# Deformable attention layer followed by a directional-pooling convolution block, in fp32

A Trainium2 kernel in raw Bass, and a series of changes to it. Each change is traced through the code, then its result is given.

Five engine streams run side by side and are ordered only by semaphores. The first layer walks five chunks of image columns: the tensor engine computes offset convolutions into PSUM banks, the scalar and vector engines turn them into sampling weights and apply them to shifted copies of the values, and a projection plus the input gives `x1`. The second layer normalises `x1`, runs two biased branch convolutions whose results `pools` scans as reversed running maxima, and adds a pooled convolution, a skip path and a last convolution. Each normalisation `s` of the second layer passes through `mv`: the vector engine raises `stats_in` to `s + 1`, `group_mean` averages over groups by matmul and raises `stats_ps` to `s + 1`, and `pair_variance` reads the result from columns 256 on of a PSUM bank. Banks are reused between stages, so every reuse by another engine needs a wait in between.

## The inputs

The reference program's inputs, by name, type and shape:

~~~text
x: float32 [8, 64, 16, 16]
L0_conv_Wq: float32 [64, 64]
L0_conv_Wk: float32 [64, 64]
L0_conv_Wv: float32 [64, 64]
L0_conv_off_w: float32 [144, 64, 3, 3]
L0_conv_off_b: float32 [144]
L0_conv_attn_w: float32 [72, 64, 3, 3]
L0_conv_attn_b: float32 [72]
L0_conv_Wo: float32 [64, 64]
L1_conv_p1_w: float32 [32, 64, 3, 3]
L1_conv_p1_b: float32 [32]
L1_conv_p2_w: float32 [32, 64, 3, 3]
L1_conv_p2_b: float32 [32]
L1_conv_p_w: float32 [64, 32, 3, 3]
L1_conv_p_gn_g: float32 [64]
L1_conv_p_gn_b: float32 [64]
L1_conv_c1_w: float32 [64, 64, 1, 1]
L1_conv_gn1_g: float32 [64]
L1_conv_gn1_b: float32 [64]
L1_conv_c2_w: float32 [64, 64, 3, 3]
L1_conv_c2_b: float32 [64]
~~~

## The kernel

This version passes the check below. Parts that the changes do not touch are left out, as marked.

~~~python
from contextlib import ExitStack
import numpy as np
import concourse.bass as bass
from concourse import mybir
ALU = mybir.AluOpType
ACT = mybir.ActivationFunctionType
F32 = mybir.dt.float32
F32R = mybir.dt.float32r
I32 = mybir.dt.int32
AX_X = mybir.AxisListType.X
N, C, H, W = 8, 64, 16, 16
HEADS, KS = 8, 3
K2 = KS * KS
HD = C // HEADS
CD = 32
P = 128
HALF = N // 2
DUO = 2
HW = H * W
PW = W + 2
NCH = 3 * K2 * HEADS
KHW = K2 * HEADS * W
EPS = 1e-5
LO_ROW = 32
STEP = 0.5 * (W - 1) * (2.0 / W)
CHUNKS = ((0, 2), (2, 4), (6, 4), (10, 4), (14, 2))
NC = len(CHUNKS)
XM = 4
CKM = K2 * XM * HEADS
CXM = XM * HEADS
CVM = XM * C
CONV_BANKS = ((1,), (0, 1), (0, 1), (0, 1), (0,))
WIN = 2
ND = 2 * WIN + 1
PADX = W - 1
VW = W + 2 * PADX
FULL = 2 * (W - 1) + 1
DX = [1, 2, 2, 2, 1]
ROWS = (2, 1, 3, 0, 4)
CELL0 = {2: 0, 1: 5, 3: 10, 0: 15, 4: 18}
CELLS = 21
GROUPS = ((0, 8, 2), (8, 15, 3), (15, 18, 4))
OWN_ROW = 4
APPLY = (4, 2, 1, 3, 0)
RANGES = ((0, 5), (5, 9), (9, PW))
BEFORE = (0, 1, 2, 0, 0)
BETWEEN = (3, 2, 2, 0, 0)
WARM_LOAD, WARM_START, WARM_CHUNK = 14, 18, (0, 0, 0, 16, 10)
WARM_IN = (4, 2)
PARTS = 3
G0, G_IN, G_C1, G_P, NORMS = 0, 1, 3, 4, 6
C_GT = 0
C_GB = C_GT + 2 * P
C_GD = C_GB + P
C_RAMP = C_GD + P
C_ID = C_RAMP + 2 * W - 1
NCONST = C_ID + P
def shape_constants():
    c = np.zeros((P, NCONST), np.float32)
    i = np.arange(P)
    c[i, C_ID + i] = 1
    same_group = (i[:, None] % C) // 2 == (i[None, :] % C) // 2
    c[:, C_GB:C_GB + P] = 0.5 * (same_group & (i[:, None] // C == i[None, :] // C))
    c[:, C_GD:C_GD + P] = c[:, C_GB:C_GB + P] * np.where(i[:, None] == i[None, :], 1, -1)
    for half in range(2):
        c[:, C_GT + half * P:C_GT + (half + 1) * P] = 0.5 * (same_group & (i[:, None] // C == half))
    c[:, C_RAMP:C_RAMP + 2 * W - 1] = np.arange(1 - W, W)
    return c
def build(nc, x, consts, w_off, w_v, off_bias, w_o, w12, b12, wp, wc1, wc2, vecs, out):
    with ExitStack() as ctx:
        def sb(name, shape, dt=F32):
            return ctx.enter_context(nc.sbuf_tensor(name, shape, dt))
        def sem(name):
            return ctx.enter_context(nc.semaphore(name))
# ... lines 75 to 114 left out
        vec_s = sb("vec_s", [P, 5])
        b12_s = sb("b12_s", [P, C])
        bn = sb("bn", [P, NORMS, HALF, 6])
        mv = sb("mv", [P, NORMS, HALF, 2])
# ... lines 119 to 125 left out
        with ExitStack() as conv_scope:
            def conv_sb(name, shape, dt=F32R):
                return conv_scope.enter_context(nc.sbuf_tensor(name, shape, dt))
# ... lines 129 to 145 left out
        psum = ctx.enter_context(nc.psum_tensor("bank", [P, 8, 512], F32))
# ... lines 147 to 217 left out
        far_ts = sem("far_ts")
        far_y = sem("far_y")
        far_added = sem("far_added")
        v_dram = nc.dram_tensor("v_rows", [P + 2 * (H - 1) * N, W * C], F32, kind="Internal").ap()
        block = ctx.enter_context(nc.Block())
        x_d = x.rearrange("n c h w -> n c (h w)")
        out_d = out.rearrange("(a n) c h w -> n a c (h w)", a=2)
        lo, hi = slice(0, C), slice(C, P)
        def inner(tile, n0, n, part=slice(0, P)):
            return tile[part, n0:n0 + n, 1:H + 1, 1:W + 1]
        def rows_cols(ap):
            return ap.rearrange("p (y x) -> p y x", x=W)
        def norm_cols(s):
            return HALF if s == G_C1 else DUO
        def pair_stats(s):
            b = {G_IN: 2, G_IN + 1: 7, G_C1: 2, G_P: 0, G_P + 1: 4}[s]
            return bank[b][:, HW:HW + 3 * norm_cols(s)]
        def cell_blocks(c, g):
            q0, q1, _ = GROUPS[g]
            cols = (q1 - q0) * CHUNKS[c][1] * HEADS
            n = -(-cols // P)
            return n, cols // n, 2 * g, bank[(2, 3, 2)[g]]
        def cells_ps(c, i):
            cx = CHUNKS[c][1] * HEADS
            if CELL0[i] >= GROUPS[-1][0]:
                return bank[3][:, 2 * P:2 * P + 3 * cx]
            return cell_bank[:, CELL0[i] * cx:(CELL0[i] + 5) * cx]
        R12_BANK, C1_BANK, P_BANK, OUT_BANK = (0, 4), (2, 6), (0, 4), (2, 6)
        def pair_banks(b):
            return psum[:, b:b + 2, 0:HW]
        @block.sync
        def _(sp):
            sp.dma_start(x_b[lo, :, :], x_d[0:HALF].rearrange("n c p -> c n p")).then_inc(ld_x[0], 16)
            sp.dma_start(cst[:, 0:C_GB], consts[:, 0:C_GB]).then_inc(ld_gt, 16)
            sp.dma_start(w_raw[lo], w_off).then_inc(ld_w0[1], 16)
            sp.wait_ge(bias_zero, 1)
            for row in (0, LO_ROW):
                sp.dma_start(bias_s[row:row + 1, :], off_bias).then_inc(ld_w0[2], 16)
            for rows in (lo, hi):
                sp.dma_start(w_v_s[rows, :], w_v).then_inc(ld_w0[0], 16)
            sp.dma_start(w_o_s[:, :], w_o).then_inc(ld_w0[3], 16)
            sp.dma_start(cst[:, C_GB:], consts[:, C_GB:]).then_inc(ld_cst, 16)
            sp.dma_start(vec_s[:, :], vecs).then_inc(ld_vec, 16)
            sp.wait_ge(bias_zero, 2)
            for row in (0, C):
                for b in range(2):
                    sp.dma_start(b12_s[row:row + 1, b * CD:(b + 1) * CD],
                                 b12[b * C:b * C + CD].rearrange("c o -> o c")).then_inc(ld_vec, 16)
            sp.wait_ge(v_ready, 1)
            for i in (4, 1, 3, 0):
                d = (i - WIN) * N
                dst, src = (slice(0, P - d), slice(d, P)) if d > 0 else (slice(-d, P), slice(0, P + d))
                sp.dma_start(v[dst, i, WIN:WIN + W, :], v[src, WIN, WIN:WIN + W, :]).then_inc(v_moved[i], 16)
            for rows in (lo, hi):
                for b in range(2):
                    sp.dma_start(w12_s[rows, :, b * CD:(b + 1) * CD], w12[b]).then_inc(ld_w12, 16)
                sp.dma_start(wc1_s[rows, :], wc1).then_inc(ld_c, 16)
                sp.dma_start(wc2_s[rows, :, :], wc2).then_inc(ld_c, 16)
            sp.wait_ge(wp_zero, 1)
            for half in range(2):
                for k in range(2):
                    rows = slice(half * C + k * CD, half * C + (k + 1) * CD)
                    sp.dma_start(wp_s[rows, :, k, :], wp).then_inc(ld_wp, 16)
            sp.wait_ge(flag_sb, 1)
            count = sp.value_load(vcount[0:1, 0:1], min_val=0, max_val=2 * NC * P)
            with sp.If(count > 0):
# ... lines 284 to 291 left out
                with sp.Fori(0, FULL) as k:
                    sp.wait_ge(far_row_done, k + 1)
                    sp.dma_start(vfar[:, PADX:PADX + W, :].rearrange("p x c -> p (x c)"),
                                 v_dram[bass.ds(k * N, P), :]).then_inc(far_v, 16)
            for n in range(HALF):
                sp.wait_ge(res_ready, n + 1)
                sp.dma_start(out_d[n, 0], res[lo, n, :]).then_inc(stored, 16)
                if n < DUO:
                    sp.dma_start(out_d[n, 1], res[hi, n, :]).then_inc(stored, 16)
            sp.wait_ge(stored, 2 * 16 * HALF)
        @block.gpsimd
        def _(pool):
            nc.gpsimd.memset(ones[:, :], 1.0).then_inc(zeroed, 1)
            nc.gpsimd.memset(bias_s[:, :], 0.0).then_inc(bias_zero, 1)
            nc.gpsimd.memset(b12_s[:, :], 0.0).then_inc(bias_zero, 1)
            nc.gpsimd.memset(half_pow[:, :], -0.5)
            nc.gpsimd.memset(eps_t[:, :, 0], 0.0)
# ... lines 309 to 316 left out
            def rstd(s, cols):
                pool.wait_ge(var_ready, s + 1)
                nc.gpsimd.tensor_tensor(ab[:, s, 2, 0:cols], ab[:, s, 1, 0:cols], half_pow[:, 0:cols],
                                        ALU.pow).then_inc(rstd_ready, 1)
            rstd(G0, N)
            pool.wait_ge(rstd_ready, 1)
            pool.wait_ge(w_high, 3)
            row = slice(LO_ROW, LO_ROW + 1)
            nc.gpsimd.tensor_tensor(bias_r[row, :], bias_s[row, :], bias_r[row, :].bitcast(F32),
                                    ALU.subtract).then_inc(w_split, 1)
            pool.wait_ge(w_split, 2)
# ... lines 328 to 337 left out
        DVE_IMAGES = 6
        def image_parts(n):
            rows = (lo, hi)[n // HALF]
            return (g_t[:, 1:W + 1, 1:H + 1, n].rearrange("p x y -> p y x"), rows_cols(x_b[rows, n % HALF, :]),
                    ab[rows, G0, 2, n:n + 1], ab[rows, G0, 3, n:n + 1])
        @block.scalar
        def _(act):
            act.dma_start(x_b[hi, :, :], x_d[HALF:N].rearrange("n c p -> c n p")).then_inc(ld_x[1], 16)
            act.dma_start(w_raw[hi], w_off).then_inc(ld_w0[1], 16)
            act.wait_ge(zeroed, 1)
            nc.scalar.activation(warm[:, :], ones[:, :], ACT.Sigmoid)
            act.wait_ge(ld_w0[1], 32)
            act.wait_ge(zeroed, 2)
            nc.scalar.activation(w_pair[hi, 0::2, :], w_raw[hi, 1::KS, :], ACT.Copy).then_inc(w_high, 1)
            nc.scalar.activation(w_cross[:, :, :], w_raw, ACT.Copy).then_inc(w_high, 1)
            act.wait_ge(g_zero, 1)
            act.wait_ge(norm_ready, 1)
            for n in range(DVE_IMAGES, N):
                to, image, scale, shift = image_parts(n)
                nc.scalar.activation(to, image, ACT.Identity, bias=shift, scale=scale).then_inc(g_ready, 1)
            def copy_high(r):
                act.wait_ge(g_high, r + 1)
                xa, xb = RANGES[r]
                xl = max(xa, 1)
                nc.scalar.activation(g_pair[hi, xl - 1:xb - 1], g_pair[lo, xl:xb], ACT.Copy)
                nc.scalar.activation(g_cross[hi, xa:xb], g_pair[lo, xa:xb], ACT.Copy).then_inc(g_copied, 1)
            act.wait_ge(ld_w0[2], 32)
            nc.scalar.activation(bias_r[:, :], bias_s[:, :], ACT.Copy).then_inc(w_high, 1)
            copy_high(0)
            copy_high(1)
            def copy_values():
                act.wait_ge(v_zero, 1)
                act.wait_ge(v_ps, 1)
                for b in range(4):
                    last = nc.scalar.activation(v[:, WIN, WIN + 4 * b:WIN + 4 * (b + 1), :],
                                                bank[4 + b][:, :].rearrange("p (x q) -> p x q", q=P)[:, :, 0:C],
                                                ACT.Copy)
                last.then_inc(v_ready, 1)
            def copy_offsets(c):
                x0 = CHUNKS[c][0]
                act.wait_ge(off_ps, c + 1)
                if c == 0:
                    for j in range(2):
# ... lines 381 to 389 left out
            def distances(c, d0, d1):
                x0, w = CHUNKS[c]
                ck = K2 * w * HEADS
                xs = slice(x0, x0 + w)
                act.wait_ge(u_ready, c + 1)
                if d0 == 0:
                    nc.scalar.activation(mod[:, :, xs, :], u[:, 2 * K2:, xs, :], ACT.Sigmoid).then_inc(mod_ready, 1)
                    if c >= 2:
                        act.wait_ge(hat_used, c - 1)
                for d in range(d0, d1):
                    nc.scalar.activation(
                        hat[:, c % 2, d, 0:2 * ck].rearrange("p (k x h) -> p k x h", x=w, h=HEADS),
                        u[:, 0:2 * K2, xs, :], ACT.Abs, bias=float(WIN - d), scale=STEP).then_inc(dist_done, 1)
            def hats(c):
                ck = K2 * CHUNKS[c][1] * HEADS
                act.wait_ge(dist_done, ND * (c + 1))
                nc.scalar.activation(beyond[:, 0:2 * ck], hat[:, c % 2, WIN, 0:2 * ck], ACT.Relu, bias=-float(WIN),
                                     accum_out=vfar_sum[:, c:c + 1]).then_inc(far_test, 1)
                act.wait_ge(far_test, c + 1)
                nc.scalar.activation(hat[:, c % 2, :, 0:2 * ck], hat[:, c % 2, :, 0:2 * ck], ACT.Relu, bias=1.0,
                                     scale=-1.0).then_inc(hat_ready, 1)
            def copy_sums(c, g):
                n, size, b0, bank_ps = cell_blocks(c, g)
                act.wait_ge(tap_ps, len(GROUPS) * c + g + 1)
                if c:
                    act.wait_ge(cell_ps, len(GROUPS) * (c - 1) + g + 1)
                nc.scalar.activation(cell_t[0:size, b0:b0 + n, :],
                                     bank_ps[0:size, 0:n * P].rearrange("p (b q) -> p b q", q=P),
                                     ACT.Copy).then_inc(cell_ts, 1)
            def evacuate(c):
                x0, w = CHUNKS[c]
                act.wait_ge(part_used, ND * (c + 1))
                nc.scalar.activation(comb_t[:, x0 // 2:(x0 + w) // 2, :],
                                     comb_bank[:, 0:w * C].rearrange("p (j q) -> p j q", q=P),
                                     ACT.Copy).then_inc(comb_ts, 1)
# ... lines 425 to 444 left out
                    copy_offsets(c + 2)
            evacuate(NC - 1)
            def affine_c(g):
                act.wait_ge(norm_ready, 2)
                for r in range(2):
                    n = DUO * g + r
                    nc.scalar.activation(c_aff[:, n, :], pair_banks(C1_BANK[g])[:, r], ACT.Identity,
                                         bias=ab[:, G_C1, 3, n:n + 1],
                                         scale=ab[:, G_C1, 2, n:n + 1]).then_inc(caff_ready, 1)
            def second_input(g):
                n = DUO * g
                act.wait_ge(pre_ready, n + 1)
                act.wait_ge(norm_ready, g + 3)
                nc.scalar.activation(inner(g2, n, 1)[:, 0], rows_cols(pre[:, n, :]), ACT.Relu,
                                     bias=ab[:, G_P + g, 3, 0:1]).then_inc(g2_ready, 1)
            act.wait_ge(ld_vec, 80)
            act.wait_ge(x1_ready, 1)
            nc.scalar.activation(x1_b, x1[:, :, :], ACT.Identity, bias=vec_s[:, 4:5]).then_inc(x1_b_ready, 1)
            affine_c(0)
            second_input(0)
            affine_c(1)
            second_input(1)
            for n in range(DUO, HALF):
                act.wait_ge(res_ready, n + 1)
                act.dma_start(out_d[n, 1], res[hi, n, :]).then_inc(stored, 16)
        @block.vector
        def _(ve):
            steps = [0]
            def tick(ins):
                steps[0] += 1
                ins.then_inc(step, 1)
                return steps[0]
            def link(ins):
                ve.wait_ge(step, tick(ins))
            def norm_stats(s, views):
                cols = len(views)
                for n, view in enumerate(views):
                    last = nc.vector.bn_stats(bn[:, s, n, :], view)
                link(last)
                norm_totals(s, cols)
            def norm_totals(s, cols):
                for n in range(cols):
                    last = nc.vector.bn_aggr(mv[:, s, n, :], bn[:, s, n, :])
                if s == G0:
                    link(last)
                    link(nc.vector.tensor_tensor(sq[:, s, 0:cols], mv[:, s, 0:cols, 0], mv[:, s, 0:cols, 0], ALU.mult))
                    last = nc.vector.tensor_tensor(mv[:, s, 0:cols, 1], mv[:, s, 0:cols, 1], sq[:, s, 0:cols], ALU.add)
                last.then_inc(stats_in, 1)
            def variance(s, cols, stat):
                ve.wait_ge(stats_ps, s + 1)
                link(nc.vector.tensor_copy(ab[:, s, 0:2, 0:cols], stat.rearrange("p (n t) -> p t n", t=2)))
                link(nc.vector.tensor_tensor(sq[:, s, 0:cols], ab[:, s, 0, 0:cols], ab[:, s, 0, 0:cols], ALU.mult))
                nc.vector.scalar_tensor_tensor(ab[:, s, 1, 0:cols], ab[:, s, 1, 0:cols], EPS, sq[:, s, 0:cols],
                                               ALU.add, ALU.subtract).then_inc(var_ready, 1)
            def pair_variance(s):
                ve.wait_ge(stats_ps, s + 1)
                cols = norm_cols(s)
                means = pair_stats(s)[:, 0:2 * cols].rearrange("p (n t) -> p t n", t=2)
                apart = pair_stats(s)[:, 2 * cols:]
                for j in range(cols):
                    last = nc.vector.tensor_scalar(ab[:, s, 1, j:j + 1], apart[:, j:j + 1], apart[:, j:j + 1],
                                                   means[:, 1, j:j + 1], ALU.mult, ALU.add)
                last.then_inc(var_ready, 1)
                link(nc.vector.tensor_copy(ab[:, s, 0, 0:cols], means[:, 0]))
            def affine(s, cols, gamma=None, beta=None, extra=None):
                ve.wait_ge(rstd_ready, s + 1)
                scale, shift = ab[:, s, 2, 0:cols], ab[:, s, 3, 0:cols]
                if gamma is not None:
                    link(nc.vector.tensor_scalar(scale, scale, gamma, None, ALU.mult))
                ins = nc.vector.scalar_tensor_tensor(shift, ab[:, s, 0, 0:cols], -1.0, scale, ALU.mult, ALU.mult)
                if beta is not None:
                    link(ins)
                    ins = nc.vector.tensor_scalar(shift, shift, beta, extra, ALU.add, ALU.add)
                ins.then_inc(norm_ready, 1)
            def far_displacements():
                def wait(n):
                    ve.wait_ge(far, n)
                def run(base, steps):
                    for j, ins in enumerate(steps):
                        ins().then_inc(far, 1)
                        wait(base + j + 1)
                    ve.sem_inc(far_runs, 1)
                    return base + len(steps)
# ... lines 528 to 530 left out
                def hat_steps(a, src, i):
                    t = fdist[:, a]
                    ramp = cst[:, bass.ds(C_RAMP + i, 1)]
                    return [lambda: nc.vector.tensor_copy(fmove[:, :], ramp),
                            lambda: nc.vector.tensor_scalar(t, src, STEP, fmove[:, 0:1], ALU.mult, ALU.subtract),
                            lambda: nc.vector.scalar_tensor_tensor(t, t, -1.0, t, ALU.mult, ALU.min),
                            lambda: nc.vector.tensor_scalar(t, t, 1.0, 0.0, ALU.add, ALU.max)]
                def row_steps(i):
                    return hat_steps(1, uy, i) + [
                        lambda: nc.vector.tensor_tensor(fdist[:, 1], fdist[:, 1], m, ALU.mult)]
                def cell_steps(i):
                    return hat_steps(0, ux, i) + [
                        lambda: nc.vector.tensor_tensor(fprod, fdist[:, 0], fdist[:, 1], ALU.mult),
                        lambda: nc.vector.tensor_reduce(fcell[:, :], fprod.rearrange("p k q -> p q k"),
                                                        AX_X, ALU.add),
                        lambda: nc.vector.tensor_tensor(
                            fpart.rearrange("p x (h e) -> p (x h) e", e=HD),
                            vfar[:, bass.ds(i, W), :].rearrange("p x (h e) -> p (x h) e", e=HD),
                            fcell[:, :].unsqueeze(2).to_broadcast([P, W * HEADS, HD]), ALU.mult),
                        lambda: nc.vector.tensor_tensor(far_sum, far_sum, fpart, ALU.add)]
                ROW, CELL = 5, 8
# ... lines 552 to 572 left out
            def add_input(par, j0, j1):
                def columns(t):
                    return t[:, :, :].rearrange("p n (y j a) -> p a j y n", a=2, j=W // 2)[:, par, j0:j1]
                return nc.vector.tensor_tensor(columns(x1), y0_banks[par][:, :].rearrange(
                    "p (j y n) -> p j y n", y=H, n=HALF)[:, j0:j1], columns(x_b), ALU.add)
            def residual(c):
                x0, w = CHUNKS[c]
                ve.wait_ge(y0_ps, c + 1)
                for par in range(2):
                    last = add_input(par, x0 // 2, (x0 + w) // 2)
                return last
# ... lines 584 to 614 left out
            def chunk(c):
# ... lines 616 to 619 left out
                def product(i):
                    nd, d0, q0 = 2 * DX[i] + 1, WIN - DX[i], CELL0[i]
                    return nc.vector.tensor_tensor(
                        prod[:, 0:K2 * CELLS * cx].rearrange("p (k q s) -> p q k s", k=K2, s=cx)[:, q0:q0 + nd],
                        hat[:, c % 2, d0:d0 + nd, 0:ck].rearrange("p d (k s) -> p d k s", s=cx),
                        wy[:, i:i + 1, 0:ck].rearrange("p d (k s) -> p d k s", s=cx).to_broadcast([P, nd, K2, cx]),
                        ALU.mult)
                def apply(i):
# ... lines 628 to 645 left out
                    v0 = v[:, i, xa:xa + w, :]
                    moved = bass.AP(v0.tensor, v0.offset, [v0.ap[0], [C, nd], [HD, cx], [1, HD]])
                    nc.vector.tensor_tensor(part[:, n % PARTS, 0:nd, 0:cv].rearrange("p d (q e) -> p d q e", e=HD),
                                            moved, weights.unsqueeze(3).to_broadcast([P, nd, cx, HD]),
# ... lines 650 to 683 left out
            def window_test():
                ve.wait_ge(far_test, NC)
                nc.vector.tensor_scalar(vflag[:, 0, :], vmin[:, :], 0.0, None, ALU.is_le)
                nc.vector.tensor_scalar(vflag[:, 1, :], vfar_sum[:, :], 0.0, None, ALU.is_gt).then_inc(flag_in, 1)
# ... lines 688 to 696 left out
            def x1_stats(g):
                norm_stats(G_IN + g, [x1[:, DUO * g + j, :] for j in range(DUO)])
            def first_input(g):
                s = G_IN + g
                ve.wait_ge(rstd_ready, s + 1)
                for j in range(DUO):
                    n = DUO * g + j
                    nc.vector.tensor_scalar(inner(g1, n, 1)[:, 0], rows_cols(x1[:, n, :]), ab[:, s, 0, j:j + 1],
                                            ab[:, s, 2, j:j + 1], ALU.subtract, ALU.mult).then_inc(g1_ready, 1)
            ve.wait_ge(x1_ready, 1)
            x1_stats(0)
            pair_variance(G_IN)
            x1_stats(1)
            ve.wait_ge(borders, 1)
            first_input(0)
            pair_variance(G_IN + 1)
            first_input(1)
            ve.wait_ge(ld_vec, 80)
            nc.vector.tensor_scalar(neg_b[:, :], vec_s[:, 4:5], -1.0, None, ALU.mult).then_inc(neg_ready, 1)
            def c1_stats(g):
                ve.wait_ge(c_ps, g + 1)
                for r in range(2):
                    last = nc.vector.bn_stats(bn[:, G_C1, DUO * g + r, :], pair_banks(C1_BANK[g])[:, r])
                return last
            def reverse(ap):
                n = ap.ap[-1][1]
                return bass.AP(ap.tensor, ap.offset + n - 1, [ap.ap[0], [-1, n]])
            def pools(g):
                ve.wait_ge(r12_ps, g + 1)
                both = pair_banks(R12_BANK[g])
                for b, rows in ((0, lo), (1, hi)):
                    for r, to in enumerate((lo, hi)):
                        nc.vector.tensor_tensor_scan(reverse(maxima[to, g, b]), reverse(keep[rows, :]),
                                                     reverse(both[rows, r]), 0.0, ALU.mult,
                                                     ALU.max).then_inc(scanned, 1)
                ve.wait_ge(scanned, 4 * (g + 1))
                nc.vector.tensor_tensor(pooled[:, g, 1:H + 1, 1:W + 1],
                                        maxima[:, g, 0].rearrange("p (x y) -> p y x", y=H),
                                        rows_cols(maxima[:, g, 1]), ALU.add).then_inc(pooled_ready, 1)
            def p_stats(g):
                ve.wait_ge(p_ps, g + 1)
                norm_stats(G_P + g, [pair_banks(P_BANK[g])[:, r] for r in range(2)])
            def both_branches(g):
                s = G_P + g
                ve.wait_ge(rstd_ready, s + 1)
                scale = ab[:, s, 2, 0:DUO]
                link(nc.vector.tensor_scalar(scale, scale, vec_s[:, 0:1], None, ALU.mult))
                for r in range(2):
                    n = DUO * g + r
                    ve.wait_ge(caff_ready, n + 1)
                    nc.vector.scalar_tensor_tensor(pre[:, n, :], pair_banks(P_BANK[g])[:, r], ab[:, s, 2, r:r + 1],
                                                   c_aff[:, n, :], ALU.mult, ALU.add).then_inc(pre_ready, 1)
                    if r == 0:
                        nc.vector.scalar_tensor_tensor(ab[:, s, 3, 0:DUO], ab[:, s, 0, 0:DUO], -1.0, scale, ALU.mult,
                                                       ALU.mult).then_inc(norm_ready, 1)
                ve.wait_ge(norm_ready, g + 3)
# ... lines 753 to 755 left out
            def results(g):
                ve.wait_ge(o_ps, g + 1)
                for k in range(DUO):
                    n = DUO * g + k
                    nc.vector.scalar_tensor_tensor(res[:, n, :], pair_banks(OUT_BANK[g])[:, k], neg_b[:, 0:1],
                                                   x1_b[:, n, :], ALU.max, ALU.add).then_inc(res_ready, 1)
# ... lines 762 to 764 left out
            link(c1_stats(1))
            norm_totals(G_C1, HALF)
            p_stats(0)
            pair_variance(G_C1)
            pair_variance(G_P)
            affine(G_C1, HALF, vec_s[:, 2:3], vec_s[:, 3:4], vec_s[:, 1:2])
            both_branches(0)
            p_stats(1)
            pair_variance(G_P + 1)
            both_branches(1)
            ve.wait_ge(neg_ready, 1)
            ve.wait_ge(x1_b_ready, 1)
            results(0)
            results(1)
        @block.tensor
        def _(pe):
            ident = cst[:, C_ID:C_ID + P]
            def group_means(s, cols, out_ap, mats):
                pe.wait_ge(stats_in, s + 1)
                for i, m in enumerate(mats):
                    last = nc.tensor.matmul(out_ap[:, 2 * cols * i:2 * cols * (i + 1)], cst[:, m:m + P],
                                            mv[:, s, 0:cols, :].rearrange("p n t -> p (n t)"), start=True, stop=True)
                last.then_inc(stats_ps, 1)
            def group_mean(s):
                stat, cols = pair_stats(s), norm_cols(s)
                if s != G_IN:
                    pe.wait_ge(stats_in, s + 1)
                for half, rows in enumerate((lo, hi)):
                    nc.tensor.matmul(stat[rows, 0:2 * cols], cst[rows, C_GB + half * C:C_GB + (half + 1) * C],
                                     eps_t[rows, 0:cols, :].rearrange("p n t -> p (n t)"), start=True, stop=False)
                if s == G_IN:
                    pe.wait_ge(stats_in, s + 1)
                for half, rows in enumerate((lo, hi)):
                    nc.tensor.matmul(stat[rows, 0:2 * cols], cst[rows, C_GB + half * C:C_GB + (half + 1) * C],
                                     mv[rows, s, 0:cols, :].rearrange("p n t -> p (n t)"), start=False, stop=True)
                for half, rows in enumerate((lo, hi)):
                    last = nc.tensor.matmul(stat[rows, 2 * cols:], cst[rows, C_GD + half * C:C_GD + (half + 1) * C],
                                            mv[rows, s, 0:cols, 0], start=True, stop=True)
                last.then_inc(stats_ps, 1)
            def keep_warm(n, ps):
                for _ in range(n):
                    nc.tensor.matmul(ps.rearrange("p (a q) -> p a q", q=P), ones_r[:, :],
                                     ones_r[:, :].unsqueeze(1).to_broadcast([P, 4, P]), start=True, stop=True)
            pe.wait_ge(zeroed, 2)
            keep_warm(WARM_LOAD, bank[0][:, :])
            pe.wait_ge(ld_gt, 16)
            group_means(G0, HALF, bank[7], (C_GT, C_GT + P))
            keep_warm(WARM_START, bank[0][:, :])
            def values():
                pe.wait_ge(w_pair_ready, 3)
                for ready in (g_low, g_copied):
                    pe.wait_ge(ready, len(RANGES))
                for x in range(W):
                    for src, w in ((g_pair, w_v_pair), (g_cross, w_v_cross)):
                        last = nc.tensor.matmul(bank[4 + x // 4][:, (x % 4) * P:(x % 4 + 1) * P].rearrange(
                            "p (a c) -> p a c", c=C), src[:, x + 1, 1:H + 1, :].rearrange("p y n -> p (y n)"),
                            w[:, :].unsqueeze(1).to_broadcast([P, 2, C]), start=(src is g_pair),
                            stop=(src is g_cross))
                last.then_inc(v_ps, 1)
            def column_ps(c, j):
                if c == 0:
                    return bank[1 + j][:, j * NCH:(j + 1) * NCH]
                return bank[CONV_BANKS[c][j // 2]][:, (j % 2) * NCH:(j % 2 + 1) * NCH]
            def pair_taps(c, j):
                x = CHUNKS[c][0] + j
                if j == 0:
                    last_column = min(sum(CHUNKS[c]) + 2, PW - 1)
                    ranges = 1 + sum(xb <= last_column for _, xb in RANGES)
                    for ready in (g_low, g_copied):
                        pe.wait_ge(ready, ranges)
                if c and j == (2 if c == 1 else 0):
                    pe.wait_ge(u_ready, c)
                for t in range(2 * KS):
                    ky, single = t // 2, t % 2
                    nc.tensor.matmul(column_ps(c, j), g_pair[:, x + 2 * single, ky:ky + H, :].rearrange("p y n -> p (y n)"),
                                     w_pair[:, t, :], start=(t == 0), stop=False)
            def cross_taps(c, j):
                x = CHUNKS[c][0] + j
                for t in range(K2):
                    ky, kx = t // KS, t % KS
                    nc.tensor.matmul(column_ps(c, j), g_cross[:, x + kx, ky:ky + H, :].rearrange("p y n -> p (y n)"),
                                     w_cross[:, t, :], start=False, stop=False)
                last = nc.tensor.matmul(column_ps(c, j), ones_r[:, :], bias_r[:, :], start=False, stop=True)
                if j == CHUNKS[c][1] - 1:
                    last.then_inc(off_ps, 1)
            def conv_column(c, j):
                pair_taps(c, j)
                cross_taps(c, j)
            def tap_sum(c, g):
                q0, _, rows = GROUPS[g]
                n, size, _, out_ps = cell_blocks(c, g)
                cx = CHUNKS[c][1] * HEADS
                pe.wait_ge(prod_ready, (len(ROWS) - 1) * c + rows)
                for b in range(n):
                    for t in range(K2):
                        at = (t * CELLS + q0) * cx + b * size
                        last = nc.tensor.matmul(out_ps[0:size, b * P:(b + 1) * P], prod[:, at:at + size], ident,
                                                start=(b == 0 and t == 0), stop=(b == n - 1 and t == K2 - 1),
                                                is_transpose=True)
                last.then_inc(tap_ps, 1)
            def cells_back(c, g):
                q0, q1, _ = GROUPS[g]
                n, size, b0, _ = cell_blocks(c, g)
                cx = CHUNKS[c][1] * HEADS
                pe.wait_ge(cell_ts, len(GROUPS) * c + g + 1)
                out_ps = cells_ps(c, 0) if g == len(GROUPS) - 1 else cell_bank[:, q0 * cx:q1 * cx]
                for b in range(n):
                    last = nc.tensor.transpose(out_ps[:, b * size:(b + 1) * size], cell_t[0:size, b0 + b, :],
                                               cst[0:size, C_ID:C_ID + size])
                last.then_inc(cell_ps, 1)
# ... lines 875 to 886 left out
            def project(out_banks, src, j0, j1, done):
                for par in range(2):
                    rows = slice(par * C, (par + 1) * C)
                    for half in range(2):
                        last = nc.tensor.matmul(
                            out_banks[par][half * C:(half + 1) * C, j0 * C:j1 * C], w_o_s[rows, :],
                            src[rows, j0:j1, :].rearrange("p j (y n) -> p j y n", n=N)[
                                :, :, :, half * HALF:(half + 1) * HALF], start=True, stop=True)
                last.then_inc(done, 1)
            def y0(c):
                x0, w = CHUNKS[c]
                pe.wait_ge(comb_ts, c + 1)
                project(y0_banks, comb_t, x0 // 2, (x0 + w) // 2, y0_ps)
# ... lines 900 to 916 left out
            for c in range(NC):
# ... lines 918 to 930 left out
                if c == NC - 1:
                    pe.wait_ge(flag_in, 1)
                    nc.tensor.matmul(bank[1][0:1, 0:2 * NC], ones[:, :],
                                     vflag[:, :, :].rearrange("p a c -> p (a c)"), start=True,
                                     stop=True).then_inc(flag_ps, 1)
# ... lines 936 to 943 left out
            with pe.If(count > 0):
                pe.wait_ge(far_ts, 1)
                for j in range(W // 2):
                    last = nc.tensor.transpose(bank[j // 4][:, (j % 4) * P:(j % 4 + 1) * P],
                                               far_sum[:, 2 * j:2 * j + 2, :].rearrange("p x c -> p (x c)"), ident)
                last.then_inc(far_tp, 1)
                pe.wait_ge(far_ts, 2)
                project(y0_banks, far_t, 0, W // 2, far_y)
            def branch_bias(g):
                for r, rows in enumerate((lo, hi)):
                    for b in range(2):
                        for k in range(2):
                            cols = slice(b * C + k * CD, b * C + (k + 1) * CD)
                            nc.tensor.matmul(bank[R12_BANK[g] + r][cols, 0:HW], b12_s[rows, b * CD:(b + 1) * CD],
                                             ones[rows, :].to_broadcast([C, HW]), start=True, stop=False)
            keep_warm(WARM_IN[0], bank[3][:, :])
            group_mean(G_IN)
            pe.wait_ge(ld_vec, 80)
            for g in range(2):
                branch_bias(g)
            keep_warm(WARM_IN[1], bank[3][:, :])
            group_mean(G_IN + 1)
            def image(ap):
                return ap.rearrange("p (y x) -> p y x", x=W)
            def window(tile, rows, n, t):
                ky, kx = t // KS, t % KS
                return tile[rows, n, ky:ky + H, kx:kx + W]
            def transposed(tile, rows, n, t):
                return window(tile, rows, n, t).rearrange("p y x -> p x y")
            def branch_conv(g):
                for t in range(K2):
                    for r, rows in enumerate((lo, hi)):
                        for b in range(2):
                            for k in range(2):
                                cols = slice(b * C + k * CD, b * C + (k + 1) * CD)
                                last = nc.tensor.matmul(image(bank[R12_BANK[g] + r][cols, 0:HW]),
                                                        w12_s[rows, t, b * CD:(b + 1) * CD],
                                                        (transposed, window)[b](g1, rows, DUO * g + k, t),
                                                        start=False, stop=(t == K2 - 1))
                last.then_inc(r12_ps, 1)
            def skip_conv(g):
                for r, rows in enumerate((lo, hi)):
                    for k in range(2):
                        last = nc.tensor.matmul(image(bank[C1_BANK[g] + r][k * C:(k + 1) * C, 0:HW]), wc1_s[rows, :],
                                                window(g1, rows, DUO * g + k, K2 // 2), start=True, stop=True)
                last.then_inc(c_ps, 1)
            def pool_conv(g, between):
                pe.wait_ge(pooled_ready, g + 1)
                for t in range(K2):
                    if t in between:
                        group_mean(between[t])
                    for r, rows in enumerate((lo, hi)):
                        for k in range(2):
                            last = nc.tensor.matmul(image(bank[P_BANK[g] + r][k * C:(k + 1) * C, 0:HW]),
                                                    wp_s[rows, t, k, :], window(pooled, rows, g, t),
                                                    start=(t == 0), stop=(t == K2 - 1))
                last.then_inc(p_ps, 1)
            def out_conv(g, between):
                pe.wait_ge(g2_ready, g + 1)
                pe.wait_ge(g2_half, g + 1)
                for t in range(K2):
                    if t in between:
                        group_mean(between[t])
                    for k, rows in enumerate((lo, hi)):
                        for r in range(2):
                            last = nc.tensor.matmul(image(bank[OUT_BANK[g] + k][r * C:(r + 1) * C, 0:HW]),
                                                    wc2_s[rows, t, :], window(g2, rows, DUO * g + r, t),
                                                    start=(t == 0), stop=(t == K2 - 1))
                last.then_inc(o_ps, 1)
# ... lines 1013 to 1015 left out
            for g in range(2):
                pe.wait_ge(g1_ready, DUO * (g + 1))
                branch_conv(g)
                skip_conv(g)
            pool_conv(0, {})
            pool_conv(1, {0: G_C1, 3: G_P})
            out_conv(0, {3: G_P + 1})
            out_conv(1, {})
_LAYOUT = ("x", "consts", "w_off", "w_v", "off_bias", "w_o", "w12", "b12", "wp", "wc1", "wc2", "vecs")
def kernel(**inputs):
    import numpy as _np
    import concourse.bacc as _bacc
    from concourse import mybir as _mybir
    from concourse.bass_utils import run_bass_kernel_spmd as _run
    a = {k: _np.asarray(v) for k, v in inputs.items()}
    l0 = {k[8:]: v for k, v in a.items() if k.startswith("L0_conv_")}
    l1 = {k[8:]: v for k, v in a.items() if k.startswith("L1_conv_")}
    def by_tap(off, attn):
        off = off.reshape((HEADS, K2, 2) + off.shape[1:])
        attn = attn.reshape((1, HEADS, K2) + attn.shape[1:])
        both = _np.concatenate([_np.moveaxis(off, 2, 0), attn])
        return _np.swapaxes(both, 1, 2).reshape((NCH,) + attn.shape[3:])
    w = by_tap(l0["off_w"], l0["attn_w"]).transpose(1, 2, 3, 0)
    w_off = w.reshape(C, K2, NCH)
    taps = lambda t: t.transpose(1, 2, 3, 0).reshape(t.shape[1], K2, t.shape[0])
    twice = lambda t: _np.concatenate([t, t])
    arrays = {
        "x": a["x"], "consts": shape_constants(), "w_off": w_off, "w_v": l0["Wv"].T,
        "off_bias": by_tap(l0["off_b"], l0["attn_b"]).reshape(1, NCH),
        "w_o": twice(l0["Wo"].T),
        "w12": _np.stack([taps(l1["p1_w"]), taps(l1["p2_w"])]),
        "b12": _np.concatenate([twice(l1["p1_b"]), twice(l1["p2_b"])]).reshape(P, 1),
        "wp": taps(l1["p_w"]), "wc1": l1["c1_w"][:, :, 0, 0].T, "wc2": taps(l1["c2_w"]),
        "vecs": _np.stack([twice(l1[k]) for k in ("p_gn_g", "p_gn_b", "gn1_g", "gn1_b", "c2_b")], 1),
    }
    nc = _bacc.Bacc("TRN2", target_bir_lowering=False, num_devices=1)
    feed, args = {}, []
    for name in _LAYOUT:
        t = _np.ascontiguousarray(arrays[name])
        feed[f"in_{name}"] = t
        args.append(nc.dram_tensor(f"in_{name}", t.shape, _mybir.dt.from_np(t.dtype), kind="ExternalInput").ap())
    args.append(nc.dram_tensor("out_0", (N, C, H, W), F32, kind="ExternalOutput").ap())
    build(nc, *args)
    return _run(nc, [feed], core_ids=[0]).results[0]["out_0"]
~~~

## The check

Each version is built for the chip and then run in the instruction-level simulator with its race detector on. The run must end, and the outputs must be finite and agree with the reference within bounds. A version can fail by a data race (a PSUM bank conflict among them), a semaphore race, a deadlock, NaN or inf, wrong values, a read of memory that it has not written, or a refusal by the build. The simulator fills memory that was never written with NaN and refuses most reads of bytes that still belong to an earlier tile.

## Change 1, to the kernel above

~~~diff
--- before.py
+++ after.py
@@ -260,9 +260,7 @@
             sp.dma_start(vec_s[:, :], vecs).then_inc(ld_vec, 16)
             sp.wait_ge(bias_zero, 2)
             for row in (0, C):
-                for b in range(2):
-                    sp.dma_start(b12_s[row:row + 1, b * CD:(b + 1) * CD],
-                                 b12[b * C:b * C + CD].rearrange("c o -> o c")).then_inc(ld_vec, 16)
+                sp.dma_start(b12_s[row:row + 1, :], b12).then_inc(ld_vec, 16)
             sp.wait_ge(v_ready, 1)
             for i in (4, 1, 3, 0):
                 d = (i - WIN) * N
@@ -457,7 +455,7 @@
                 act.wait_ge(norm_ready, g + 3)
                 nc.scalar.activation(inner(g2, n, 1)[:, 0], rows_cols(pre[:, n, :]), ACT.Relu,
                                      bias=ab[:, G_P + g, 3, 0:1]).then_inc(g2_ready, 1)
-            act.wait_ge(ld_vec, 80)
+            act.wait_ge(ld_vec, 48)
             act.wait_ge(x1_ready, 1)
             nc.scalar.activation(x1_b, x1[:, :, :], ACT.Identity, bias=vec_s[:, 4:5]).then_inc(x1_b_ready, 1)
             affine_c(0)
@@ -711,7 +709,7 @@
             first_input(0)
             pair_variance(G_IN + 1)
             first_input(1)
-            ve.wait_ge(ld_vec, 80)
+            ve.wait_ge(ld_vec, 48)
             nc.vector.tensor_scalar(neg_b[:, :], vec_s[:, 4:5], -1.0, None, ALU.mult).then_inc(neg_ready, 1)
             def c1_stats(g):
                 ve.wait_ge(c_ps, g + 1)
@@ -719,8 +717,9 @@
                     last = nc.vector.bn_stats(bn[:, G_C1, DUO * g + r, :], pair_banks(C1_BANK[g])[:, r])
                 return last
             def reverse(ap):
-                n = ap.ap[-1][1]
-                return bass.AP(ap.tensor, ap.offset + n - 1, [ap.ap[0], [-1, n]])
+                dims = list(ap.ap)
+                end = sum(st * (n - 1) for st, n in dims[1:])
+                return bass.AP(ap.tensor, ap.offset + end, [dims[0]] + [[-st, n] for st, n in dims[1:]])
             def pools(g):
                 ve.wait_ge(r12_ps, g + 1)
                 both = pair_banks(R12_BANK[g])
@@ -958,7 +957,7 @@
                                              ones[rows, :].to_broadcast([C, HW]), start=True, stop=False)
             keep_warm(WARM_IN[0], bank[3][:, :])
             group_mean(G_IN)
-            pe.wait_ge(ld_vec, 80)
+            pe.wait_ge(ld_vec, 48)
             for g in range(2):
                 branch_bias(g)
             keep_warm(WARM_IN[1], bank[3][:, :])
@@ -1044,7 +1043,7 @@
         "off_bias": by_tap(l0["off_b"], l0["attn_b"]).reshape(1, NCH),
         "w_o": twice(l0["Wo"].T),
         "w12": _np.stack([taps(l1["p1_w"]), taps(l1["p2_w"])]),
-        "b12": _np.concatenate([twice(l1["p1_b"]), twice(l1["p2_b"])]).reshape(P, 1),
+        "b12": _np.concatenate([l1["p1_b"], l1["p2_b"]]).reshape(1, C),
         "wp": taps(l1["p_w"]), "wc1": l1["c1_w"][:, :, 0, 0].T, "wc2": taps(l1["c2_w"]),
         "vecs": _np.stack([twice(l1[k]) for k in ("p_gn_g", "p_gn_b", "gn1_g", "gn1_b", "c2_b")], 1),
     }
~~~

The change loads each `b12_s` row with one DMA from a `(1, C)` host array, lowers the `ld_vec` waits from 80 to 48, and rewrites `reverse` to negate every free dimension. Two things are to be checked: whether `ld_vec` at 48 means that `vec_s` and both `b12_s` rows have landed, and whether `reverse` yields the intended descending pattern for every view that `pools` passes.

On the sync queue three DMAs now increment `ld_vec`: `sp.dma_start(vec_s[:, :], vecs)` and one `sp.dma_start(b12_s[row:row + 1, :], b12)` for each `row in (0, C)`. Each adds 16, so the total is 48, and the scalar, vector and tensor engines all wait for 48. By the Trainium skill's page "DMA: Bandwidth & Descriptors", data has landed once a DMA's full 16 has arrived; a value equal to the sum of all three leaves none outstanding. The host array holds 32 values of `p1_b` and then 32 of `p2_b`, so columns `b * CD:(b + 1) * CD` are branch `b`, which is what `branch_bias` slices. `sp.wait_ge(bias_zero, 2)` keeps both rows behind the memset of `b12_s`. The first place holds.

`pools` passes `maxima[to, g, b]`, `keep[rows, :]` and `both[rows, r]`. Each has one free dimension of step 1 after its partitions. For 256 elements `end` is 1 * 255 and the pattern is `[-1, 256]`, so element i is 255 - i, and a dimension of count 1 would add 0. The second place holds too.

Verdict: it passes the check.

Result: the version passed the check.

## Change 2, on top of change 1

~~~diff
--- before.py
+++ after.py
@@ -46,7 +46,7 @@
 BEFORE = (0, 1, 2, 0, 0)
 BETWEEN = (3, 2, 2, 0, 0)
 WARM_LOAD, WARM_START, WARM_CHUNK = 14, 18, (0, 0, 0, 16, 10)
-WARM_IN = (4, 2)
+WARM_IN = (5, 2)
 PARTS = 3
 G0, G_IN, G_C1, G_P, NORMS = 0, 1, 3, 4, 6
 C_GT = 0
@@ -230,7 +230,7 @@
         def norm_cols(s):
             return HALF if s == G_C1 else DUO
         def pair_stats(s):
-            b = {G_IN: 2, G_IN + 1: 7, G_C1: 2, G_P: 0, G_P + 1: 4}[s]
+            b = {G_IN: 5, G_IN + 1: 4, G_C1: 2, G_P: 0, G_P + 1: 4}[s]
             return bank[b][:, HW:HW + 3 * norm_cols(s)]
         def cell_blocks(c, g):
             q0, q1, _ = GROUPS[g]
@@ -717,9 +717,8 @@
                     last = nc.vector.bn_stats(bn[:, G_C1, DUO * g + r, :], pair_banks(C1_BANK[g])[:, r])
                 return last
             def reverse(ap):
-                dims = list(ap.ap)
-                end = sum(st * (n - 1) for st, n in dims[1:])
-                return bass.AP(ap.tensor, ap.offset + end, [dims[0]] + [[-st, n] for st, n in dims[1:]])
+                n = ap.ap[-1][1]
+                return bass.AP(ap.tensor, ap.offset + n - 1, [ap.ap[0], [-1, n]])
             def pools(g):
                 ve.wait_ge(r12_ps, g + 1)
                 both = pair_banks(R12_BANK[g])
@@ -786,13 +785,10 @@
                 last.then_inc(stats_ps, 1)
             def group_mean(s):
                 stat, cols = pair_stats(s), norm_cols(s)
-                if s != G_IN:
-                    pe.wait_ge(stats_in, s + 1)
                 for half, rows in enumerate((lo, hi)):
                     nc.tensor.matmul(stat[rows, 0:2 * cols], cst[rows, C_GB + half * C:C_GB + (half + 1) * C],
                                      eps_t[rows, 0:cols, :].rearrange("p n t -> p (n t)"), start=True, stop=False)
-                if s == G_IN:
-                    pe.wait_ge(stats_in, s + 1)
+                pe.wait_ge(stats_in, s + 1)
                 for half, rows in enumerate((lo, hi)):
                     nc.tensor.matmul(stat[rows, 0:2 * cols], cst[rows, C_GB + half * C:C_GB + (half + 1) * C],
                                      mv[rows, s, 0:cols, :].rearrange("p n t -> p (n t)"), start=False, stop=True)
~~~

The change moves the `G_IN` statistics to banks 5 and 4, puts every `stats_in` wait in `group_mean` after the `eps_t` matmuls, adds a warm-up matmul and restores one-dimensional `reverse`. Two things are to be checked: whether the early `eps_t` matmuls stay clear of vector reads in their banks, and whether the biases from `branch_bias` remain accumulable until `branch_conv` adds to them.

`pool_conv(1, {0: G_C1, 3: G_P})` reaches `group_mean(G_P)` at t = 3, and its `eps_t` matmuls now write bank 0 before the wait for `stats_in` at 5. `p_stats(0)` reads bank 0 between 4 and 5, so that pair is unordered.

`branch_bias(1)` opens groups in banks 4 and 5. `group_mean(G_IN + 1)` then issues `start=True` on both partition halves of bank 4. The Trainium skill's page "PSUM — Partial Sum Buffer" says this clears the written bits of the whole bank in those quadrants, so the first `start=False` tap of `branch_conv(1)` overwrites those biases.

A third place comes earlier on the tensor queue. `group_mean(G_IN)` raises `stats_ps` to 2, and `pair_variance(G_IN)` then reads bank 5 on 128 partitions. After that increment the tensor engine waits only for `ld_vec` before `branch_bias(1)`, which for `r` = 1 writes columns 0:256 of bank 5 in all four quadrants. No wait orders this write against that read, and disjoint columns of one bank and quadrant still collide. This data race is met first: the other two faults lie in later matmuls.

Verdict: it fails with a data race.

Result: the version failed with a data race.

~~~text
PsumBankConflict: PSUM bank conflict (core 0): DVE READ(bank) and the earlier PE WRITE(bank) both use PSUM bank 5, partitions 0-31, and nothing orders them: the earlier instruction is PE instruction #771 and engine DVE is only synchronized with PE instructions through #758. Two engines may not access one 2048-byte PSUM bank within the same 32-partition quadrant at the same time, reads included and whether or not their bytes overlap (here partitions 0-31 on PE and 0-127 on DVE): the bank is one single-ported RAM per partition and the hardware does not arbitrate. On trn2 the NEFF runs to completion and NRT reports TRAINIUM_NC_ERROR_TYPE_PSUM_COLLISION (NRT_EXEC_COMPLETED_WITH_ERR, code 1004), a colliding read can return corrupted data and a colliding Activation or DVE write is mostly dropped; measured for every pairing of a PE write, an Activation read or write and a DVE read or write in one block, clean across quadrants and across banks. Order the two with a semaphore wait, or put them on different banks. (neuron-cc's scheduler fences such pairs, in a pass concourse does not run; Tile serializes the accesses to each PSUM bank.)
[cut]
~~~

## Change 3, on top of change 1

~~~diff
--- before.py
+++ after.py
@@ -717,9 +717,8 @@
                     last = nc.vector.bn_stats(bn[:, G_C1, DUO * g + r, :], pair_banks(C1_BANK[g])[:, r])
                 return last
             def reverse(ap):
-                dims = list(ap.ap)
-                end = sum(st * (n - 1) for st, n in dims[1:])
-                return bass.AP(ap.tensor, ap.offset + end, [dims[0]] + [[-st, n] for st, n in dims[1:]])
+                n = ap.ap[-1][1]
+                return bass.AP(ap.tensor, ap.offset + n - 1, [ap.ap[0], [-1, n]])
             def pools(g):
                 ve.wait_ge(r12_ps, g + 1)
                 both = pair_banks(R12_BANK[g])
@@ -967,8 +966,6 @@
             def window(tile, rows, n, t):
                 ky, kx = t // KS, t % KS
                 return tile[rows, n, ky:ky + H, kx:kx + W]
-            def transposed(tile, rows, n, t):
-                return window(tile, rows, n, t).rearrange("p y x -> p x y")
             def branch_conv(g):
                 for t in range(K2):
                     for r, rows in enumerate((lo, hi)):
@@ -977,7 +974,7 @@
                                 cols = slice(b * C + k * CD, b * C + (k + 1) * CD)
                                 last = nc.tensor.matmul(image(bank[R12_BANK[g] + r][cols, 0:HW]),
                                                         w12_s[rows, t, b * CD:(b + 1) * CD],
-                                                        (transposed, window)[b](g1, rows, DUO * g + k, t),
+                                                        window(g1, rows, DUO * g + k, t),
                                                         start=False, stop=(t == K2 - 1))
                 last.then_inc(r12_ps, 1)
             def skip_conv(g):
~~~

The change removes `transposed`, so both branches in `branch_conv` read `g1` through `window`, and restores the one-dimensional `reverse`. Two things are to be checked: whether `reverse` still describes every view in `pools` with a single free dimension of step one, and whether the pixel order of the first branch in PSUM matches the `(x y)` order in which `pools` scans it and reads `maxima[:, g, 0]`.

`maxima[to, g, b]`, `keep[rows, :]` and `both[rows, r]` keep one free dimension of step 1 after the partitions: the integer indices drop the others, and `pair_banks` cuts columns 0:HW of a bank. `reverse` takes n = 256, starts at offset + 255 and steps by -1, which visits all 256 elements backwards. The first place holds.

In `branch_conv` the output view `image(...)` is `p (y x) -> p y x`, so column 16i + j of the bank receives the operand's element (i, j). `window` yields g1 as (y, x), and both `b` = 0 and `b` = 1 now store pixel (y, x) at 16y + x. For `b` = 0, `pools` still reads `maxima[:, g, 0].rearrange("p (x y) -> p y x", y=H)`, so `pooled` at (y, x) takes position 16x + y. That position now belongs to image row x and column y, the transposed pixel. The reversed scan also steps through neighbouring columns of a row, where this branch is meant to accumulate along y. `pooled` adds a transposed map with the wrong scan direction to the second branch, so `pool_conv` and the outputs get wrong values.

Verdict: it gives wrong values.

Result: the version gave wrong values.

~~~text
output 0 (8, 64, 16, 16): relative error 1.822e-01 (under 2e-2 is asked for); farthest at (0, 53, 5, 11): -0.39771175384521484 for 1.496315836906433
~~~

## Change 4, on top of change 1

~~~diff
--- before.py
+++ after.py
@@ -46,7 +46,7 @@
 BEFORE = (0, 1, 2, 0, 0)
 BETWEEN = (3, 2, 2, 0, 0)
 WARM_LOAD, WARM_START, WARM_CHUNK = 14, 18, (0, 0, 0, 16, 10)
-WARM_IN = (4, 2)
+WARM_IN = (5, 2)
 PARTS = 3
 G0, G_IN, G_C1, G_P, NORMS = 0, 1, 3, 4, 6
 C_GT = 0
@@ -717,9 +717,8 @@
                     last = nc.vector.bn_stats(bn[:, G_C1, DUO * g + r, :], pair_banks(C1_BANK[g])[:, r])
                 return last
             def reverse(ap):
-                dims = list(ap.ap)
-                end = sum(st * (n - 1) for st, n in dims[1:])
-                return bass.AP(ap.tensor, ap.offset + end, [dims[0]] + [[-st, n] for st, n in dims[1:]])
+                n = ap.ap[-1][1]
+                return bass.AP(ap.tensor, ap.offset + n - 1, [ap.ap[0], [-1, n]])
             def pools(g):
                 ve.wait_ge(r12_ps, g + 1)
                 both = pair_banks(R12_BANK[g])
@@ -786,13 +785,10 @@
                 last.then_inc(stats_ps, 1)
             def group_mean(s):
                 stat, cols = pair_stats(s), norm_cols(s)
-                if s != G_IN:
-                    pe.wait_ge(stats_in, s + 1)
                 for half, rows in enumerate((lo, hi)):
                     nc.tensor.matmul(stat[rows, 0:2 * cols], cst[rows, C_GB + half * C:C_GB + (half + 1) * C],
                                      eps_t[rows, 0:cols, :].rearrange("p n t -> p (n t)"), start=True, stop=False)
-                if s == G_IN:
-                    pe.wait_ge(stats_in, s + 1)
+                pe.wait_ge(stats_in, s + 1)
                 for half, rows in enumerate((lo, hi)):
                     nc.tensor.matmul(stat[rows, 0:2 * cols], cst[rows, C_GB + half * C:C_GB + (half + 1) * C],
                                      mv[rows, s, 0:cols, :].rearrange("p n t -> p (n t)"), start=False, stop=True)
~~~

The change issues the `eps_t` matmuls of every `group_mean` before its `stats_in` wait, raises the first `WARM_IN` count to 5 and restores the one-dimensional `reverse`. Two things are to be checked: whether the `eps_t` matmuls for `G_C1`, `G_P` and `G_P + 1` are ordered after the `bn_stats` reads of their banks, and whether their `start=True` leaves every open accumulation group intact.

`pool_conv(0, {})` ends with `p_ps` at 1. The tensor engine then enters `pool_conv(1, {0: G_C1, 3: G_P})`. At t = 0 `group_mean(G_C1)` waits for `stats_in` at 4, the increment of `norm_totals(G_C1, HALF)`. At t = 3 `group_mean(G_P)` issues its `eps_t` matmuls into columns 256:260 of bank 0, and only afterwards waits for 5. On the vector engine `p_stats(0)` comes after the increment to 4: it waits for `p_ps` at 1, runs `bn_stats` over banks 0 and 1, and then raises `stats_in` to 5. So the tensor engine knows of vector work up to 4, and the `bn_stats` read of bank 0 lies beyond it. The Trainium skill's page "PSUM — Partial Sum Buffer" says such a pair collides even on disjoint columns of one bank and quadrant. This is a data race.

For the open groups, at t = 3 `pool_conv(1)` accumulates in banks 4 and 5 while `G_P` starts in bank 0, whose `pool_conv(0)` group has stopped. `G_P + 1` starts in bank 4 while `out_conv(0)` fills banks 2 and 3. No open group loses its bits.

Verdict: it fails with a data race.

Result: the version failed with a data race.

~~~text
PsumBankConflict: PSUM bank conflict (core 0): PE WRITE(bank) and the earlier DVE READ(bank) both use PSUM bank 0, partitions 0-31, and nothing orders them: the earlier instruction is DVE instruction #155 and engine PE is only synchronized with DVE instructions through #154. Two engines may not access one 2048-byte PSUM bank within the same 32-partition quadrant at the same time, reads included and whether or not their bytes overlap (here partitions 0-127 on DVE and 0-63 on PE): the bank is one single-ported RAM per partition and the hardware does not arbitrate. On trn2 the NEFF runs to completion and NRT reports TRAINIUM_NC_ERROR_TYPE_PSUM_COLLISION (NRT_EXEC_COMPLETED_WITH_ERR, code 1004), a colliding read can return corrupted data and a colliding Activation or DVE write is mostly dropped; measured for every pairing of a PE write, an Activation read or write and a DVE read or write in one block, clean across quadrants and across banks. Order the two with a semaphore wait, or put them on different banks. (neuron-cc's scheduler fences such pairs, in a pass concourse does not run; Tile serializes the accesses to each PSUM bank.)
[cut]
~~~

## Change 5, on top of change 1

This one passes the check and is taken as given; later changes start from it.

~~~diff
--- before.py
+++ after.py
@@ -717,9 +717,8 @@
                     last = nc.vector.bn_stats(bn[:, G_C1, DUO * g + r, :], pair_banks(C1_BANK[g])[:, r])
                 return last
             def reverse(ap):
-                dims = list(ap.ap)
-                end = sum(st * (n - 1) for st, n in dims[1:])
-                return bass.AP(ap.tensor, ap.offset + end, [dims[0]] + [[-st, n] for st, n in dims[1:]])
+                n = ap.ap[-1][1]
+                return bass.AP(ap.tensor, ap.offset + n - 1, [ap.ap[0], [-1, n]])
             def pools(g):
                 ve.wait_ge(r12_ps, g + 1)
                 both = pair_banks(R12_BANK[g])
@@ -791,8 +790,7 @@
                 for half, rows in enumerate((lo, hi)):
                     nc.tensor.matmul(stat[rows, 0:2 * cols], cst[rows, C_GB + half * C:C_GB + (half + 1) * C],
                                      eps_t[rows, 0:cols, :].rearrange("p n t -> p (n t)"), start=True, stop=False)
-                if s == G_IN:
-                    pe.wait_ge(stats_in, s + 1)
+                pe.wait_ge(stats_in, s + 1)
                 for half, rows in enumerate((lo, hi)):
                     nc.tensor.matmul(stat[rows, 0:2 * cols], cst[rows, C_GB + half * C:C_GB + (half + 1) * C],
                                      mv[rows, s, 0:cols, :].rearrange("p n t -> p (n t)"), start=False, stop=True)
~~~

## Change 6, on top of change 5

~~~diff
--- before.py
+++ after.py
@@ -785,12 +785,11 @@
                 last.then_inc(stats_ps, 1)
             def group_mean(s):
                 stat, cols = pair_stats(s), norm_cols(s)
-                if s != G_IN:
-                    pe.wait_ge(stats_in, s + 1)
                 for half, rows in enumerate((lo, hi)):
                     nc.tensor.matmul(stat[rows, 0:2 * cols], cst[rows, C_GB + half * C:C_GB + (half + 1) * C],
                                      eps_t[rows, 0:cols, :].rearrange("p n t -> p (n t)"), start=True, stop=False)
-                pe.wait_ge(stats_in, s + 1)
+                if s == G_IN:
+                    pe.wait_ge(stats_in, s + 1)
                 for half, rows in enumerate((lo, hi)):
                     nc.tensor.matmul(stat[rows, 0:2 * cols], cst[rows, C_GB + half * C:C_GB + (half + 1) * C],
                                      mv[rows, s, 0:cols, :].rearrange("p n t -> p (n t)"), start=False, stop=True)
~~~

The change removes the `stats_in` wait ahead of the `eps_t` matmuls in `group_mean` and makes the wait after them apply to `G_IN` only. Two things are to be checked: whether the `eps_t` matmuls are ordered after the vector engine's reads of the banks they write, and whether `mv[:, s]` is complete before the tensor engine reads it for each `s` other than `G_IN`.

`group_mean(G_P)` runs at t = 3 of `pool_conv(1, {0: G_C1, 3: G_P})` and writes bank 0. `p_stats(0)` reads bank 0 once `p_ps` is 1, which `pool_conv(0)` signalled earlier. Without a `stats_in` wait nothing orders the two, so the first place fails there. That call stands late on the tensor queue.

After `group_mean(G_IN)` waits for `stats_in` at 2, the tensor engine runs 16 matmuls of `branch_bias`, behind `pe.wait_ge(ld_vec, 48)`, and `keep_warm(WARM_IN[1], bank[3][:, :])`. Then `group_mean(G_IN + 1)` reads `mv[rows, 2, 0:2, :]` with no further wait on the vector engine. On that engine the slice is written by `bn_aggr` in `x1_stats(1)`, after `pair_variance(G_IN)` has waited for `stats_ps` at 2. The increment of `stats_in` to 3 follows the write, but no wait consumes it before the read. In the other direction the write knows only tensor work up to `stats_ps` at 2. The matmul can read `mv[:, 2]` before its first write, and that write is unordered against the read: a data race on `mv`, met well before `G_P`.

Verdict: it fails with a data race.

Result: the version failed with a data race.

~~~text
RaceCondition: Single-core race (core 0)
WRITE(mv) without proper synchronization with prior op READ(mv) which is PE instruction #778, but this WRITE is only synchronized with PE instructions through #757.
Prior Instruction I-1724 :  PE Matmult out=[dt.float32@bank_set+3840:[[4096, 64], [1, 4]]] in=[dt.float32@mv_set+16:[[48, 64], [1, 4]], dt.float32@cst_set+256:[[671, 64], [1, 64]]] start_tensor_calc=False stop_tensor_calc=True tile_size=(64, 64) tile_position=(0, 0) 
Current Instruction I-719 : DVE BNStatsAggregate wait:S[step]>=20 out=[dt.float32@mv_set+16:[[48, 128], [1, 2]]] in=[dt.float32@bn_set+48:[[144, 128], [1, 6]]] 
~~~
